# A change to a kernel

A Trainium2 kernel in raw Bass for eight cores. Each change is traced through the code before it is run; then its result is given, and at the end why.

## The inputs

From the reference program:

~~~python
kernel_name = 'mk_seq_preln_d1_jaxref_1024_af4056'
def setup_inputs(seed: int = 0):
    np.random.seed(seed)
    _w = jnp.asarray
    def _L0_attn_setup():
        import jax, jax.numpy as jnp
        import numpy as np
        import math
        HIDDEN = 1024
        HEADS = 16
        HEAD = HIDDEN // HEADS
        B, N = (2, 2048)
        NEG_INF = -10000.0
        key = jax.random.key(seed)
        k1, k2, k3, k4, k5 = jax.random.split(key, 5)
        s = 1.0 / math.sqrt(HIDDEN)
        return {'encodings': jax.random.normal(k1, (B, N, HIDDEN), dtype=jnp.float32), 'attn_w': jax.random.uniform(k2, (3 * HIDDEN, HIDDEN), minval=-s, maxval=s, dtype=jnp.float32), 'attn_b': jax.random.uniform(k3, (3 * HIDDEN,), minval=-s, maxval=s, dtype=jnp.float32), 'out_w': jax.random.uniform(k4, (HIDDEN, HIDDEN), minval=-s, maxval=s, dtype=jnp.float32), 'out_b': jax.random.uniform(k5, (HIDDEN,), minval=-s, maxval=s, dtype=jnp.float32)}
    _L0_attn_in = _L0_attn_setup()
    def _L0_ffn_setup():
        import jax, jax.numpy as jnp
        import numpy as np
        D_MODEL = 1024
        M = 64
        INNER = 16
        key = jax.random.key(seed)
        ks = jax.random.split(key, 9)
        def init(k, shape, fan_in):
            bound = 1.0 / np.sqrt(fan_in)
            return jax.random.uniform(k, shape, jnp.float32, -bound, bound)
        x = jax.random.normal(ks[0], (16, 4096, D_MODEL), dtype=jnp.float32)
        Win = init(ks[1], (D_MODEL, M), D_MODEL)
        bin_ = init(ks[2], (M,), D_MODEL)
        W1 = init(ks[3], (M, INNER), 1)
        b1 = init(ks[4], (M, INNER), 1)
        W2 = init(ks[5], (M, INNER), INNER)
        b2 = init(ks[6], (M,), INNER)
        Wout = init(ks[7], (M, D_MODEL), M)
        bout = init(ks[8], (D_MODEL,), M)
        return {'x': x, 'Win': Win, 'bin_': bin_, 'W1': W1, 'b1': b1, 'W2': W2, 'b2': b2, 'Wout': Wout, 'bout': bout}
    _L0_ffn_in = _L0_ffn_setup()
    _d = {
        "L0_attn_encodings": _L0_attn_in["encodings"],
        "L0_attn_attn_w": _L0_attn_in["attn_w"],
        "L0_attn_attn_b": _L0_attn_in["attn_b"],
        "L0_attn_out_w": _L0_attn_in["out_w"],
        "L0_attn_out_b": _L0_attn_in["out_b"],
        "L0_ffn_Win": _L0_ffn_in["Win"],
        "L0_ffn_bin_": _L0_ffn_in["bin_"],
        "L0_ffn_W1": _L0_ffn_in["W1"],
        "L0_ffn_b1": _L0_ffn_in["b1"],
        "L0_ffn_W2": _L0_ffn_in["W2"],
        "L0_ffn_b2": _L0_ffn_in["b2"],
        "L0_ffn_Wout": _L0_ffn_in["Wout"],
        "L0_ffn_bout": _L0_ffn_in["bout"],
    }
    _x0 = _d["L0_attn_encodings"]
    _d["L0_attn_encodings"] = jax.random.normal(jax.random.fold_in(jax.random.key(seed), 1), (32, 2048, 1024), dtype=_x0.dtype)
    del _x0
    return _d
~~~

## The kernel

This version passes the check below. Parts that the changes do not touch are left out, as marked.

~~~python
import numpy as np
import ml_dtypes
import concourse.bass as bass
import concourse.mybir as mybir
from concourse.bass_utils import run_bass_kernel_spmd
from contextlib import ExitStack
from collections import namedtuple
F32 = mybir.dt.float32
BF16 = mybir.dt.bfloat16
AF = mybir.ActivationFunctionType
ALU = mybir.AluOpType
NSEQ = 4
T = 2048
D = 1024
NH = 16
NP = 8
NG = 4
QB = 512
Step = namedtuple("Step", "kind i a b c0 c1")
PSF_KINDS = ("QK", "V", "OP", "SC", "FC", "WO", "BR")
def rounds_of(i):
    nkt = 4 * (i % NG + 1)
    return [(i, h, k0, k0 == 0, k0 + 4 == nkt) for h in range(NH) for k0 in range(0, nkt, 4)]
def slot_place(diag, j):
    if not diag:
        return (0, 0, 512), (512, 0, 512)
    return ((0, 0, 512), (512, 128, 384)) if j == 0 else ((256, 256, 256), (512, 384, 128))
def tokens(i, nst):
    epi, nx = i - 1, i + 1
    has_n, has_e = nx < nst, 0 <= epi < nst
    C, H = [], []
    def chain(kind, st, a=0, b=0, side=()):
        C.append((kind, st, a, b, 0, list(side)))
    def after(n, *side):
        C[min(n, len(C) - 1)][5].extend(side)
    if i == 0:
        for u in (1, 2, 3):
            for k in range(2):
                chain("QK", 0, u, k)
        for t in range(4):
            chain("V", 0, t, 1)
        for u in (4, 5, 6, 7):
            for k in range(2):
                chain("QK", 0, u, k)
        lead = len(C)
    elif i < nst:
        for t in range(4):
            chain("V", i, t, 1)
        for k in range(2):
            chain("QK", i, 7, k)
        lead = len(C)
    else:
        lead = 0
    op0 = len(C)
    if has_e:
        for t in range(4):
            for r in range(2):
                chain("OP", epi, t, r)
    if has_n:
        for u in range(3):
            for k in range(2):
                chain("QK", nx, u, k)
    if has_n:
        for t in range(2):
            chain("V", nx, t, 0)
    sc = len(C)
    if has_e:
        chain("SC", epi)
    if has_n:
        for t in range(2, 4):
            chain("V", nx, t, 0)
        for k in range(2):
            chain("QK", nx, 3, k)
    if has_e:
        chain("FC", epi)
        for t in range(4):
            for r in range(2):
                H.append(("WO", epi, t, r, len(C) + (t if has_n else 0), []))
    if has_n:
        for u in range(4, 7):
            for k in range(2):
                chain("QK", nx, u, k)
    if i == 0:
        for r in range(2):
            chain("BR", 0, r, 0)
    def first_half(st, at):
        after(at, ("LS", st, 0, 0), ("LS", st, 0, 1))
        after(at + 2, ("LR", st, 0, 0))
        after(at + 3, ("LN", st, 0, 0), ("LX", st, 2, 0))
        after(at + 4, ("LN", st, 0, 1), ("LX", st, 3, 0))
    if has_n:
# ... lines 92 to 98 left out
        for t in (2, 3):
            after(lead + 2 if has_e else lead - 1, ("LN", nx, 0, t), ("T1", nx, t, 0))
        if nx + 1 < nst:
            after(lead + 5, ("LX", nx + 1, 0, 0), ("LX", nx + 1, 1, 0))
            first_half(nx + 1, len(C) - 6)
    if has_e:
        for t in range(4):
            after((1, 2, lead, lead + 1)[t] if has_n else 0, ("LXR", epi, t, 0))
            for h in range(2):
                after(max(lead - 1, 0) + 2 * t + h if has_n else 0, ("XB", epi, t, h))
            after(op0 + 2 * t + 1, ("LS", epi, 1, t))
        after(op0 + 5, ("LR", epi, 1, 0))
        after(op0 + 6, ("LN", epi, 1, 0), ("T2", epi, 0, 0), ("LN", epi, 1, 1), ("T2", epi, 1, 0))
        after(min(op0 + 9, sc - 1), ("LR", epi, 1, 1))
        after(min(op0 + 10, sc - 1), ("LN", epi, 1, 2), ("T2", epi, 2, 0), ("LN", epi, 1, 3), ("T2", epi, 3, 0))
        for j in range(8):
            after(sc + (j // 2 if has_n else 0), ("RE", epi, j, 0))
    return C, H
PART = 2
MM_US = 0.216
SLOTS = (2, 2, 2, 2)
EVEN = (1, 1, 0.5, 0.5)
def round_us(r):
    even = EVEN[r[0] % NG]
    if r[4]:
        return 0.576, 10 * 0.029, 1.20 + even * 0.642
    return 0.688, 16 * 0.029, 1.842
def plan(nst):
    out = []
    def add(kind, i, a=0, b=0, c0=0, c1=8):
        out.append(Step(kind, i, a, b, c0, c1))
    def put(tok, c0=0, c1=8):
        kind, st, a, b, _, side = tok
        add(kind, st, a, b, c0, c1)
        if c1 == 8:
            for k in side:
                add(*k)
# ... lines 136 to 153 left out
    for i in range(nst + 1):
        C, H = tokens(i, nst)
# ... lines 156 to 161 left out
        def take_short():
            nonlocal nh, spent
            if nh < len(H) and H[nh][4] <= nc_:
                put(H[nh])
                nh += 1
                spent += MM_US
                return True
            return False
        def take_part():
            nonlocal nc_, at, spent
            if nc_ >= len(C):
                return False
            put(C[nc_], at, at + PART)
            spent += PART * MM_US
            at += PART
            if at == 8:
                nc_, at = nc_ + 1, 0
            return True
# ... lines 180 to 204 left out
class Waiter:
    def __init__(self, engine):
        self.engine = engine
        self.seen = {}
    def wait_ge(self, sem, value):
        if value > self.seen.get(sem.num, 0):
            self.engine.wait_ge(sem, value)
            self.seen[sem.num] = value
def build_program(nseq=NSEQ):
    nc = bass.Bass(target_bir_lowering=False, dynamic_dma_scratch_size=2048)
    def din(name, shape, dt=F32):
        return nc.dram_tensor(name, shape, dt, kind="ExternalInput").ap()
    x_h = din("x", [nseq, T, D])
    out_h = nc.dram_tensor("out", [nseq, T, D], F32, kind="ExternalOutput").ap()
    wqk_h = din("wqk_p", [NP, 128, 2048])
    wv_h = din("wv_r", [2, 128, 4096])
    ow_h = din("ow_r", [2, 128, 4096])
    bqk_h = din("bqk", [128, 16])
    bv_h = din("bv_t", [128, 8])
    ob_h = din("ob_row", [1, D])
    win_h = din("win2", [D, 128])
# ... lines 226 to 229 left out
    fmat_h = din("fmat", [D, 64])
    wout_h = din("wout_aug", [65, D])
    tril_h = din("tril", [128, 128], BF16)
    nst = nseq * NG
    steps = plan(nst)
    rounds = [r for i in range(nst) for r in rounds_of(i)]
    with ExitStack() as st:
        def sb(name, shape, dt):
            return st.enter_context(nc.sbuf_tensor(name, shape, dt))
        s_wqk = sb("s_wqk", [128, NP * 2048], BF16)
        s_wv = sb("s_wv", [128, 2 * 4096], BF16)
        s_ow = sb("s_ow", [128, 2 * 4096], BF16)
        s_win = sb("s_win", [128, 8 * 128], BF16)
        s_fmat = sb("s_fmat", [128, 8 * 64], BF16)
        s_wout = sb("s_wout", [65, 1024], BF16)
        s_k = sb("s_k", [128, NP * T], BF16)
        s_v = sb("s_v", [128, 16 * NH * 65], BF16)
        s_q = sb("s_q", [128, NP * QB], BF16)
        s_qx = sb("s_qx", [128, NP * QB], BF16)
        s_kst = [sb(f"s_kst{k}", [128, QB], BF16) for k in range(2)]
        s_xlnT = sb("s_xlnT", [128, 8 * QB], BF16)
        s_ct = [sb(f"s_ct{i}", [128, 8 * QB], BF16) for i in range(2)]
        s_probs = [sb(f"s_probs{i}", [128, 1024], BF16) for i in range(4)]
        s_xl = [sb(f"s_xl{i}", [128, 1024], F32) for i in range(2)]
        s_xr = [sb(f"s_xr{i}", [128, 1024], F32) for i in range(4)]
        s_xln = [[sb(f"s_xln{i}{k}", [128, 1024], BF16) for k in range(2)] for i in range(2)]
        s_combn = [sb(f"s_combn{k}", [128, 512], BF16) for k in range(2)]
        s_g = sb("s_g", [65, 512], BF16)
        s_s = s_xln[1][1][:, :].bitcast(F32)
        s_ob = sb("s_ob", [128, 1024], BF16)
        s_tril = sb("s_tril", [128, 128], BF16)
        s_bqk = sb("s_bqk", [128, 16], F32)
        s_w1 = sb("s_w1", [128, 8], F32)
        s_b1 = sb("s_b1", [128, 8], F32)
        s_bin = sb("s_bin", [128, 1], F32)
        s_b2 = sb("s_b2", [64, 1], F32)
        s_eps = sb("s_eps", [128, 1], F32)
        s_st = [sb(f"s_st{i}", [128, 48], F32) for i in range(2)]
        s_mv = [sb(f"s_mv{i}", [128, 8], F32) for i in range(2)]
        s_rs = [sb(f"s_rs{i}", [128, 4], F32) for i in range(2)]
        s_rc = [sb(f"s_rc{k}", [128, 4], F32) for k in range(2)]
        psS = st.enter_context(nc.psum_tensor("psS", [128, 3072], F32))
        psO = st.enter_context(nc.psum_tensor("psO", [128, 512], F32))
        psF0 = st.enter_context(nc.psum_tensor("psF", [128, 512], F32))
        psF = [psF0[:, :], psS[:, 2048:2560], psS[:, 2560:3072]]
        ones = s_xr[0][:, 512:1024].bitcast(BF16)
        bvb = s_xr[0][:, :].bitcast(BF16)
        obr = s_xr[1][:, :].bitcast(BF16)
        bank, nth, ended, used = {}, {}, [-3, -2, -1], [0, 0, 0]
        slot, after_exp, after_chain, chain_exp = {}, {}, {}, {}
        slot_used, slot_exp = [-3, -2, -1], [0, 0, 0]
        third, open_ = False, set()
        for pos, s in enumerate(steps):
            if s.kind == "S":
                third = SLOTS[s.i % NG] == 3
                for j in range(2):
                    ring = [k for k in range(3) if k < 2 or (third and not open_ & {1, 2})]
                    k = min(ring, key=lambda r: slot_used[r])
                    slot[s.a, j], after_exp[s.a, j] = k, slot_exp[k]
                    after_chain[s.a, j] = used[1:] if k == 2 else (0, 0)
                    slot_used[k], slot_exp[k] = 2 * pos + j, 2 * s.a + j + 1
            elif s.kind in PSF_KINDS:
                key = s[:4]
                if s.c0 == 0:
                    f = min([b for b in range(1 if third else 3) if b not in open_], key=lambda b: ended[b])
                    bank[key], nth[key] = f, used[f]
                    chain_exp[key] = slot_exp[2] if f else 0
                    used[f] += 1
                    open_.add(f)
                if s.c1 == 8:
                    ended[bank[key]] = pos
                    open_.discard(bank[key])
        masks_before, m_ = [], 0
        for r in rounds:
            masks_before.append(m_)
            m_ += 2 if r[4] else 0
        def on_act(s):
            return s.kind in ("QK", "V") and s.i % NG in (1, 2) and s.i > 0
        def sem(name):
            return st.enter_context(nc.semaphore(name))
        full = [sem(f"psF{f}_full") for f in range(3)]
        free = [sem(f"psF{f}_free") for f in range(3)]
        scored, expd, masked = sem("scored"), sem("expd"), sem("masked")
        attended, recipd, normed = sem("attended"), sem("recipd"), sem("normed")
        stat = [sem(f"stat{k}") for k in range(2)]
        mean = [sem(f"mean{k}") for k in range(2)]
        lnd = [sem(f"lnvar{k}") for k in range(2)]
        rstd = [sem(f"rstd{k}") for k in range(2)]
        xlnd = [sem(f"xln{k}") for k in range(2)]
        relud, biased = sem("relud"), sem("biased")
        xt_in = [sem(f"xlnT_from{k}") for k in range(2)]
        x2t_in = [sem(f"x2lnT_from{k}") for k in range(2)]
        ct_in = [sem(f"ct_from{k}") for k in range(2)]
        q_in = [sem(f"q_from{k}") for k in range(2)]
        k_in = [sem(f"k_from{k}") for k in range(2)]
        consts, init = sem("consts_in"), sem("init_done")
        ld_xl = [sem(f"xl{t}_in") for t in range(2)]
        ld_xr = [sem(f"xr{t}_in") for t in range(4)]
        stored = [sem(f"out{t}_stored") for t in range(4)]
        ld_wqk = [sem(f"wqk{u}_in") for u in range(NP)]
        ld_wv = [sem(f"wv{r}_in") for r in range(2)]
        ld_ow = [sem(f"ow{r}_in") for r in range(2)]
        ld_ffn, ld_row = sem("ffn_in"), sem("bias_rows_in")
        blk = st.enter_context(nc.Block())
        def tok0(i):
            return divmod(i, NG)[0], divmod(i, NG)[1] * QB
        def token_cols(buf, t):
            return buf[:, :].rearrange("p (c t) -> p c t", c=8)[:, :, t * 128:(t + 1) * 128]
        def psum_ready(w, key):
            w.wait_ge(full[bank[key]], nth[key] + 1)
        def out_of_psum(w, key):
            w.wait_ge(free[bank[key]], nth[key] + 1)
        def x_source(i, t):
            return (s_xr[t], ld_xr[t], 16) if i == 0 and t >= 2 else (
                s_xl[t % 2], ld_xl[t % 2], 16 * (1 if i == 0 else 2 * i + t // 2))
        def sync(e):
            w = Waiter(e)
            for s in steps:
# ... lines 348 to 356 left out
                elif s.kind == "LXR":
# ... lines 358 to 365 left out
                    sq, o = tok0(i)
                    e.dma_start(s_xr[t][:, :], x_h[sq, o + t * 128:o + (t + 1) * 128, :]).then_inc(ld_xr[t], 16)
                elif s.kind == "T1":
                    w.wait_ge(xlnd[0], 4 * i + t + 1)
                    if i:
                        for q in range(4):
                            psum_ready(w, ("V", i - 1, q, 1))
                        for k in range(2):
                            psum_ready(w, ("QK", i - 1, 7, k))
                    e.dma_start_transpose(token_cols(s_xlnT, t), s_xln[0][t % 2][:, :]).then_inc(xt_in[t % 2], 16)
                elif s.kind == "T2":
                    w.wait_ge(xlnd[1], 4 * i + t + 1)
                    for r in range(2):
                        psum_ready(w, ("OP", i, t, r))
                    e.dma_start_transpose(token_cols(s_ct[i % 2], t),
                                          s_xln[1][t % 2][:, :]).then_inc(x2t_in[t % 2], 16)
                elif s.kind == "CT":
                    unit = i * NP + t
# ... lines 384 to 389 left out
                elif s.kind == "QK" and s.c1 == 8:
                    u = s.a
                    out_of_psum(w, s[:4])
                    if s.b:
                        src = s_kst[u % 2][:, :].rearrange("p (m e t) -> p m e t", m=2, e=2)
                        o = u * T + (i % NG) * QB
                        dst = s_k[:, o:o + QB].rearrange("p (m h t) -> p m h t", m=2, h=2)
                        for hd in range(2):
                            for par in range(2):
                                e.dma_start(dst[64 * par:64 * par + 64, :, hd, :],
                                            src[64 * hd:64 * hd + 64, :, par, :]).then_inc(k_in[u % 2], 16)
                    else:
                        c = slice(u * QB, (u + 1) * QB)
                        e.dma_start(s_qx[0:64, c], s_q[64:128, c]).then_inc(q_in[u % 2], 16)
                        e.dma_start(s_qx[64:128, c], s_q[0:64, c]).then_inc(q_in[u % 2], 16)
                elif s.kind == "WO" and s.b == 1:
                    out_of_psum(w, ("WO", i, t, 0))
                    out_of_psum(w, ("WO", i, t, 1))
                    sq, o = tok0(i)
                    e.dma_start(out_h[sq, o + t * 128:o + (t + 1) * 128, :], s_xr[t][:, :]).then_inc(stored[t], 16)
            for t in range(4):
                w.wait_ge(stored[t], 16 * nst)
        def tensor(e):
            w = Waiter(e)
            def chain(s, f, lhs, rhs, rows=128):
                for c in range(s.c0, s.c1):
                    mm = e.matmul(psF[f][0:rows, :], lhs(c), rhs(c), start=c == 0, stop=c == 7,
                                  skip_group_check=True)
                    if c == 7:
                        mm.then_inc(full[f], 1)
            for s in steps:
                i, a, b = s.i, s.a, s.b
                if s.kind in PSF_KINDS:
                    key = s[:4]
                    f = bank[key]
                    if s.c0 == 0:
                        if nth[key]:
                            w.wait_ge(free[f], nth[key])
                        if chain_exp[key]:
                            w.wait_ge(expd, chain_exp[key])
                if s.kind == "S":
                    _, h, k0, _, diag = rounds[a]
                    u, hd = divmod(h, 2)
                    w.wait_ge(q_in[u % 2], 32 * (4 * i + u // 2 + 1))
                    w.wait_ge(k_in[u % 2], 64 * (4 * i + u // 2 + 1))
                    for j in range(2):
                        if after_exp[a, j]:
                            w.wait_ge(expd, after_exp[a, j])
                        for k in range(2):
                            if after_chain[a, j][k]:
                                w.wait_ge(free[k + 1], after_chain[a, j][k])
                        ko = u * T + (k0 + 2 * j + hd) * 128
                        for half in range(2):
                            col, q0, nq = slot_place(diag, j)[half]
# ... lines 444 to 446 left out
                            mm = e.matmul(psS[:, o:o + nq], s_k[lo:lo + 64, ko:ko + 128],
                                          q[lo:lo + 64, u * QB + q0:u * QB + q0 + nq],
                                          start=True, stop=True, skip_group_check=True)
                        mm.then_inc(scored, 1)
                elif s.kind == "A":
                    _, h, k0, first, last = rounds[a]
                    head = i * NH + h
                    if first:
                        w.wait_ge(init, 1)
                        if head:
                            w.wait_ge(normed, head)
                        for t in range(4):
                            out_of_psum(w, ("V", i, t, h // 8))
                    for j in range(2):
# ... lines 461 to 464 left out
                        P = s_probs[(a % 2) * 2 + j]
                        for half in range(2):
                            kt = k0 + 2 * j + half
                            col, q0, _ = slot_place(last, j)[half]
                            for t in range(q0 // 128, 4):
                                o = col + t * 128 - q0
                                mm = e.matmul(psO[:, t * 65:(t + 1) * 65], P[:, o:o + 128],
                                              s_v[:, (kt * NH + h) * 65:(kt * NH + h + 1) * 65],
                                              start=first and j == 0 and half == 0 and t == 0,
                                              stop=last and j == 1 and half == 1, skip_group_check=True)
                    mm.then_inc(attended, 1)
                elif s.kind == "QK":
                    if i == 0 and s.c0 == 0:
                        w.wait_ge(ld_wqk[a], 16)
                    for k in range(2):
                        w.wait_ge(xt_in[k], 32 * (i + 1))
                    o = a * 2048 + b * 128
                    chain(s, f, lambda c: s_wqk[:, o + c * 256:o + c * 256 + 128],
                          lambda c: s_xlnT[:, c * QB:(c + 1) * QB])
                elif s.kind == "V":
                    if i == 0 and s.c0 == 0:
                        w.wait_ge(ld_wv[b], 16)
                    w.wait_ge(xt_in[a % 2], 32 * i + 16 * (a // 2 + 1))
                    chain(s, f, lambda c: s_xlnT[:, c * QB + a * 128:c * QB + (a + 1) * 128],
                          lambda c: s_wv[:, b * 4096 + c * 512:b * 4096 + (c + 1) * 512])
                elif s.kind == "OP":
                    for k in range(2):
                        w.wait_ge(ct_in[k], 64 * (i + 1))
                    ct = s_ct[i % 2]
                    chain(s, f, lambda c: ct[:, c * QB + a * 128:c * QB + (a + 1) * 128],
                          lambda c: s_ow[:, b * 4096 + c * 512:b * 4096 + (c + 1) * 512])
                elif s.kind == "SC":
                    for k in range(2):
                        w.wait_ge(x2t_in[k], 32 * (i + 1))
                    w.wait_ge(ld_ffn, 48)
                    ct = s_ct[i % 2]
                    chain(s, f, lambda c: s_win[:, c * 128:(c + 1) * 128],
                          lambda c: ct[:, c * QB:(c + 1) * QB])
                elif s.kind == "FC":
                    w.wait_ge(relud, 8 * (i + 1))
                    ct = s_ct[i % 2]
                    chain(s, f, lambda c: s_fmat[:, c * 64:(c + 1) * 64],
                          lambda c: ct[:, c * QB:(c + 1) * QB], rows=64)
                elif s.kind == "WO":
                    out_of_psum(w, ("FC", i, 0, 0))
                    e.matmul(psF[f], s_g[0:65, a * 128:(a + 1) * 128], s_wout[0:65, b * 512:(b + 1) * 512],
                             start=True, stop=True, skip_group_check=True).then_inc(full[f], 1)
                elif s.kind == "BR":
                    w.wait_ge(ld_ow[a], 16)
                    w.wait_ge(ld_row, 32)
                    w.wait_ge(init, 1)
                    for c in range(s.c0, s.c1):
                        e.matmul(psF[f], bvb[:, c:c + 1].broadcast_to([128, 128]),
                                 s_ow[:, a * 4096 + c * 512:a * 4096 + (c + 1) * 512],
                                 start=c == 0, stop=False, skip_group_check=True)
                    if s.c1 == 8:
                        e.matmul(psF[f], ones[0:1, 0:128], obr[0:1, a * 512:(a + 1) * 512],
                                 start=False, stop=True, skip_group_check=True).then_inc(full[f], 1)
        def evacuate(e, w, s):
            i, a, b = s.i, s.a, s.b
            key = s[:4]
            f = bank[key]
            act = on_act(s)
            if s.kind == "QK":
                dst = s_kst[a % 2][:, :] if b else s_q[:, a * QB:(a + 1) * QB]
                if b and 4 * i + a // 2:
                    w.wait_ge(k_in[a % 2], 64 * (4 * i + a // 2))
                bias = s_bqk[:, a + 8 * b:a + 8 * b + 1]
                w.wait_ge(consts, 16 * 6)
                psum_ready(w, key)
                if act:
                    e.activation(dst, psF[f], AF.Identity, bias=bias).then_inc(free[f], 1)
                else:
                    e.tensor_scalar(dst, psF[f], bias, None, ALU.add).then_inc(free[f], 1)
                return
            tt = (i % NG) * 4 + a
            dst = s_v[:, (tt * NH + 8 * b) * 65:(tt * NH + 8 * b + 8) * 65].rearrange(
                "p (h l) -> p h l", l=65)[:, :, 0:64]
            src = psF[f].rearrange("p (h l) -> p h l", l=64)
            psum_ready(w, key)
            if act:
                e.copy(dst, src).then_inc(free[f], 1)
            else:
                e.tensor_copy(dst, src).then_inc(free[f], 1)
        def vector(e):
            w = Waiter(e)
            e.memset(s_eps[:, :], 1e-5)
            e.memset(s_g[64:65, :], 1.0)
            e.memset(ones[0:1, 0:128], 1.0)
            e.memset(s_v[:, :].rearrange("p (t l) -> p t l", l=65)[:, :, 64:65], 1.0).then_inc(init, 1)
            nstat = [0, 0]
            for s in steps:
# ... lines 557 to 573 left out
                elif s.kind == "LS":
# ... lines 575 to 579 left out
                    for h in range(2):
                        if a:
                            out_of_psum(w, ("OP", i, b, h))
                        e.bn_stats(s_st[a][:, b * 12 + h * 6:b * 12 + h * 6 + 6],
                                   src[:, h * 512:(h + 1) * 512]).then_inc(stat[a], 1)
                        nstat[a] += 1
                    w.wait_ge(stat[a], nstat[a])
                    e.bn_aggr(s_mv[a][:, b * 2:b * 2 + 2], s_st[a][:, b * 12:b * 12 + 12]).then_inc(mean[a], 1)
                elif s.kind == "LN":
# ... lines 589 to 591 left out
                    if a and i:
                        w.wait_ge(relud, 8 * i)
                    if i or b >= 2:
                        w.wait_ge(done, 32 * i + 16 * (b // 2))
# ... lines 596 to 603 left out
                elif s.kind in ("QK", "V"):
                    if not on_act(s):
                        evacuate(e, w, s)
                elif s.kind == "OP" or s.kind == "WO":
                    xr = s_xr[a][:, b * 512:(b + 1) * 512]
                    w.wait_ge(biased, 8 * i + 2 * a + b + 1)
                    psum_ready(w, key)
                    e.tensor_tensor(xr, psF[bank[key]], xr, ALU.add).then_inc(free[bank[key]], 1)
                elif s.kind == "SC":
                    if i:
                        w.wait_ge(relud, 8 * i)
                    w.wait_ge(consts, 16 * 6)
                    psum_ready(w, key)
                    e.tensor_scalar(s_s, psF[bank[key]], s_bin[:, 0:1], None,
                                    ALU.add).then_inc(free[bank[key]], 1)
                elif s.kind == "FC":
                    if i:
                        psum_ready(w, ("WO", i - 1, 3, 1))
                        psum_ready(w, ("WO", i - 1, 3, 0))
                    psum_ready(w, key)
                    e.tensor_scalar(s_g[0:64, :], psF[bank[key]][0:64, :], s_b2[:, 0:1], None,
                                    ALU.add).then_inc(free[bank[key]], 1)
                elif s.kind == "BR":
                    psum_ready(w, key)
                    e.tensor_copy(s_ob[:, a * 512:(a + 1) * 512],
                                  psF[bank[key]]).then_inc(free[bank[key]], 1)
        def scalar(e):
            w = Waiter(e)
            for dst, src in ((s_tril, tril_h), (s_bqk, bqk_h), (s_w1, w1_h), (s_b1, b1_h), (s_bin, bin_h),
                             (s_b2, b2_h)):
                e.dma_start(dst[:, :], src).then_inc(consts, 16)
            for s in steps:
                i, a, b = s.i, s.a, s.b
                if s.kind == "S":
                    diag = rounds[a][4]
                    for j in range(2):
                        c0, c1 = (0, 1024) if not diag else (0, 896) if j == 0 else (256, 640)
                        if a >= 2:
                            w.wait_ge(attended, a - 1)
                        w.wait_ge(scored, 2 * a + j + 1)
                        o = slot[a, j] * 1024
                        e.activation(s_probs[(a % 2) * 2 + j][:, c0:c1], psS[:, o + c0:o + c1], AF.Exp, bias=0.0,
                                     scale=0.125).then_inc(expd, 1)
                elif s.kind == "LR":
                    w.wait_ge(init, 1)
                    w.wait_ge(mean[a], 4 * i + 2 * b + 2)
                    var = s_mv[a][:, b * 4:b * 4 + 4].rearrange("p (j k) -> p j k", k=2)[:, :, 1:2]
                    rs = s_rs[a][:, 2 * b:2 * b + 2]
                    e.activation(rs.unsqueeze(2), var, AF.Ln, bias=s_eps[:, 0:1]).then_inc(lnd[a], 1)
                    w.wait_ge(lnd[a], 2 * i + b + 1)
                    e.activation(rs, rs, AF.Exp, scale=-0.5).then_inc(rstd[a], 1)
                elif s.kind == "RE":
                    out_of_psum(w, ("SC", i, 0, 0))
                    w.wait_ge(consts, 16 * 6)
                    e.activation(s_ct[i % 2][:, a * QB:(a + 1) * QB], s_s, AF.Relu,
                                 bias=s_b1[:, a:a + 1], scale=s_w1[:, a:a + 1]).then_inc(relud, 1)
                elif s.kind in ("QK", "V") and s.c1 == 8 and on_act(s):
                    evacuate(e, w, s)
        def gpsimd(e):
            w = Waiter(e)
            def wqk(u):
                e.dma_start(s_wqk[:, u * 2048:(u + 1) * 2048], wqk_h[u]).then_inc(ld_wqk[u], 16)
            def wv(r):
                e.dma_start(s_wv[:, r * 4096:(r + 1) * 4096], wv_h[r]).then_inc(ld_wv[r], 16)
            wqk(0)
            wv(0)
            for k in range(2):
                w.wait_ge(xt_in[k], 32)
            for u in range(1, 4):
                wqk(u)
            wv(1)
            for u in range(4, 8):
                wqk(u)
            for r in range(2):
                e.dma_start(s_ow[:, r * 4096:(r + 1) * 4096], ow_h[r]).then_inc(ld_ow[r], 16)
            e.dma_start(s_win[:, :].rearrange("p (c f) -> p c f", c=8),
                        win_h.rearrange("(c p) f -> p c f", c=8)).then_inc(ld_ffn, 16)
            e.dma_start(s_fmat[:, :].rearrange("p (c f) -> p c f", c=8),
                        fmat_h.rearrange("(c p) f -> p c f", c=8)).then_inc(ld_ffn, 16)
            e.dma_start(s_wout[:, :], wout_h).then_inc(ld_ffn, 16)
            e.dma_start(bvb[:, 0:8], bv_h).then_inc(ld_row, 16)
            e.dma_start(obr[0:1, 0:1024], ob_h).then_inc(ld_row, 16)
            w.wait_ge(consts, 16 * 6)
            for s in steps:
                i, a, b = s.i, s.a, s.b
                if s.kind == "S":
                    if not rounds[a][4]:
                        continue
                    for j in range(2):
                        c0, step = (0, 512) if j == 0 else (256, 256)
                        dg = s_probs[(a % 2) * 2 + j][:, c0:c0 + 2 * step].rearrange(
                            "p (h c) -> p h c", h=2)[:, :, 0:128]
                        tri = s_tril[:, :].unsqueeze(1).broadcast_to([128, 2, 128])
                        w.wait_ge(expd, 2 * a + j + 1)
                        e.tensor_tensor(dg, dg, tri, ALU.mult).then_inc(masked, 1)
                elif s.kind == "XB":
                    for r in range(2):
                        out_of_psum(w, ("BR", 0, r, 0))
                    w.wait_ge(ld_xr[a], 16 * (i + 1 + (a >= 2)))
                    c = slice(b * 512, (b + 1) * 512)
                    e.tensor_tensor(s_xr[a][:, c], s_xr[a][:, c], s_ob[:, c], ALU.add).then_inc(biased, 1)
        blk.sync(sync)
# ... lines 706 to 731 left out
    def by_half(w):
        return np.ascontiguousarray(
            w.reshape(8, 128, 2, 512).transpose(2, 1, 0, 3).reshape(2, 128, 4096))
    bqk = np.ascontiguousarray(
        np.concatenate([ab[q_rows].reshape(8, 128), ab[k_rows].reshape(8, 128)], axis=0).T)
    def halves(w):
        return np.ascontiguousarray(
            np.concatenate([w[:, 0::2], w[:, 1::2]], axis=0).astype(np.float32))
# ... lines 740 to 742 left out
        for par in range(2):
# ... lines 744 to 758 left out
def kernel(**inputs):
    x = np.asarray(inputs["L0_attn_encodings"])
    shared = prep_inputs(inputs)
    nc = build_program(NSEQ)
    in_maps = []
    for core in range(8):
        m = dict(shared)
        m["x"] = np.ascontiguousarray(x[core * NSEQ:(core + 1) * NSEQ])
        in_maps.append(m)
    res = run_bass_kernel_spmd(nc, in_maps, core_ids=list(range(8)))
    return np.concatenate([r["out"] for r in res.results], axis=0)
~~~

## The check

Each version is built for the chip and then run in the instruction-level simulator with its race detector on. The run must end, and the outputs must be finite and agree with the reference within bounds. A version can fail by a data race, a semaphore race, a deadlock, NaN or inf, wrong values, a read of memory that it has not written, or a refusal by the build. The simulator fills memory that was never written with NaN and refuses most reads of bytes that still belong to an earlier tile.

## Change 1, to the kernel above

~~~diff
--- before.py
+++ after.py
@@ -34,12 +34,12 @@
     def after(n, *side):
         C[min(n, len(C) - 1)][5].extend(side)
     if i == 0:
-        for u in (1, 2, 3):
+        for u in (1, 2, 3, 4):
             for k in range(2):
                 chain("QK", 0, u, k)
         for t in range(4):
             chain("V", 0, t, 1)
-        for u in (4, 5, 6, 7):
+        for u in (5, 6, 7):
             for k in range(2):
                 chain("QK", 0, u, k)
         lead = len(C)
@@ -56,22 +56,32 @@
         for t in range(4):
             for r in range(2):
                 chain("OP", epi, t, r)
+    if i == 0:
+        for t in range(4):
+            chain("V", nx, t, 0)
     if has_n:
         for u in range(3):
             for k in range(2):
                 chain("QK", nx, u, k)
-    if has_n:
+    if has_n and has_e:
         for t in range(2):
             chain("V", nx, t, 0)
     sc = len(C)
-    if has_e:
+    if i == nst:
+        for g in range(2):
+            chain("SC", epi, g)
+            chain("FC", epi, g)
+            for t in (2 * g, 2 * g + 1):
+                for r in range(2):
+                    H.append(("WO", epi, t, r, len(C), []))
+    elif has_e:
         chain("SC", epi)
     if has_n:
-        for t in range(2, 4):
+        for t in range(2 if has_e else 4, 4):
             chain("V", nx, t, 0)
         for k in range(2):
             chain("QK", nx, 3, k)
-    if has_e:
+    if has_e and i < nst:
         chain("FC", epi)
         for t in range(4):
             for r in range(2):
@@ -107,6 +117,15 @@
             for h in range(2):
                 after(max(lead - 1, 0) + 2 * t + h if has_n else 0, ("XB", epi, t, h))
             after(op0 + 2 * t + 1, ("LS", epi, 1, t))
+    if i == nst:
+        for t in (1, 3):
+            after(op0 + 2 * t + 1, ("LR", epi, 1, t // 2))
+            for q in (t - 1, t):
+                after(op0 + 2 * t + 1, ("LN", epi, 1, q), ("T2", epi, q, 0))
+        for g in range(2):
+            for j in range(8):
+                after(sc + 2 * g, ("RE", epi, j, g))
+    elif has_e:
         after(op0 + 5, ("LR", epi, 1, 0))
         after(op0 + 6, ("LN", epi, 1, 0), ("T2", epi, 0, 0), ("LN", epi, 1, 1), ("T2", epi, 1, 0))
         after(min(op0 + 9, sc - 1), ("LR", epi, 1, 1))
@@ -116,7 +135,7 @@
     return C, H
 PART = 2
 MM_US = 0.216
-SLOTS = (2, 2, 2, 2)
+SLOTS = (2, 2, 2, 3)
 EVEN = (1, 1, 0.5, 0.5)
 def round_us(r):
     even = EVEN[r[0] % NG]
@@ -255,7 +274,7 @@
         s_xln = [[sb(f"s_xln{i}{k}", [128, 1024], BF16) for k in range(2)] for i in range(2)]
         s_combn = [sb(f"s_combn{k}", [128, 512], BF16) for k in range(2)]
         s_g = sb("s_g", [65, 512], BF16)
-        s_s = s_xln[1][1][:, :].bitcast(F32)
+        s_s = [s_xln[1][1][:, :].bitcast(F32) for _ in range(nst - 1)] + [s_xln[0][1][:, :].bitcast(F32)]
         s_ob = sb("s_ob", [128, 1024], BF16)
         s_tril = sb("s_tril", [128, 128], BF16)
         s_bqk = sb("s_bqk", [128, 16], F32)
@@ -264,6 +283,7 @@
         s_bin = sb("s_bin", [128, 1], F32)
         s_b2 = sb("s_b2", [64, 1], F32)
         s_eps = sb("s_eps", [128, 1], F32)
+        s_warm = sb("s_warm", [128, 1], F32)
         s_st = [sb(f"s_st{i}", [128, 48], F32) for i in range(2)]
         s_mv = [sb(f"s_mv{i}", [128, 8], F32) for i in range(2)]
         s_rs = [sb(f"s_rs{i}", [128, 4], F32) for i in range(2)]
@@ -290,6 +310,8 @@
                     slot_used[k], slot_exp[k] = 2 * pos + j, 2 * s.a + j + 1
             elif s.kind in PSF_KINDS:
                 key = s[:4]
+                if s.kind in ("OP", "SC", "FC", "WO") and s.i == nst - 1:
+                    third = False
                 if s.c0 == 0:
                     f = min([b for b in range(1 if third else 3) if b not in open_], key=lambda b: ended[b])
                     bank[key], nth[key] = f, used[f]
@@ -320,8 +342,8 @@
         xt_in = [sem(f"xlnT_from{k}") for k in range(2)]
         x2t_in = [sem(f"x2lnT_from{k}") for k in range(2)]
         ct_in = [sem(f"ct_from{k}") for k in range(2)]
-        q_in = [sem(f"q_from{k}") for k in range(2)]
-        k_in = [sem(f"k_from{k}") for k in range(2)]
+        q_in = [sem(f"q{u}_in") for u in range(NP)]
+        k_in = [sem(f"k{u}_in") for u in range(NP)]
         consts, init = sem("consts_in"), sem("init_done")
         ld_xl = [sem(f"xl{t}_in") for t in range(2)]
         ld_xr = [sem(f"xr{t}_in") for t in range(4)]
@@ -331,6 +353,13 @@
         ld_ow = [sem(f"ow{r}_in") for r in range(2)]
         ld_ffn, ld_row = sem("ffn_in"), sem("bias_rows_in")
         blk = st.enter_context(nc.Block())
+        def passes(i):
+            return 2 if i == nst - 1 else 1
+        def pass_tokens(i, g):
+            n = QB // passes(i)
+            return slice(g * n, (g + 1) * n)
+        def relus(i, g):
+            return 8 * (i + g + 1)
         def tok0(i):
             return divmod(i, NG)[0], divmod(i, NG)[1] * QB
         def token_cols(buf, t):
@@ -397,11 +426,11 @@
                         for hd in range(2):
                             for par in range(2):
                                 e.dma_start(dst[64 * par:64 * par + 64, :, hd, :],
-                                            src[64 * hd:64 * hd + 64, :, par, :]).then_inc(k_in[u % 2], 16)
+                                            src[64 * hd:64 * hd + 64, :, par, :]).then_inc(k_in[u], 16)
                     else:
                         c = slice(u * QB, (u + 1) * QB)
-                        e.dma_start(s_qx[0:64, c], s_q[64:128, c]).then_inc(q_in[u % 2], 16)
-                        e.dma_start(s_qx[64:128, c], s_q[0:64, c]).then_inc(q_in[u % 2], 16)
+                        e.dma_start(s_qx[0:64, c], s_q[64:128, c]).then_inc(q_in[u], 16)
+                        e.dma_start(s_qx[64:128, c], s_q[0:64, c]).then_inc(q_in[u], 16)
                 elif s.kind == "WO" and s.b == 1:
                     out_of_psum(w, ("WO", i, t, 0))
                     out_of_psum(w, ("WO", i, t, 1))
@@ -413,7 +442,8 @@
             w = Waiter(e)
             def chain(s, f, lhs, rhs, rows=128):
                 for c in range(s.c0, s.c1):
-                    mm = e.matmul(psF[f][0:rows, :], lhs(c), rhs(c), start=c == 0, stop=c == 7,
+                    mv = rhs(c)
+                    mm = e.matmul(psF[f][0:rows, 0:mv.shape[-1]], lhs(c), mv, start=c == 0, stop=c == 7,
                                   skip_group_check=True)
                     if c == 7:
                         mm.then_inc(full[f], 1)
@@ -430,8 +460,8 @@
                 if s.kind == "S":
                     _, h, k0, _, diag = rounds[a]
                     u, hd = divmod(h, 2)
-                    w.wait_ge(q_in[u % 2], 32 * (4 * i + u // 2 + 1))
-                    w.wait_ge(k_in[u % 2], 64 * (4 * i + u // 2 + 1))
+                    w.wait_ge(q_in[u], 32 * (i + 1))
+                    w.wait_ge(k_in[u], 64 * (i + 1))
                     for j in range(2):
                         if after_exp[a, j]:
                             w.wait_ge(expd, after_exp[a, j])
@@ -483,7 +513,7 @@
                           lambda c: s_xlnT[:, c * QB:(c + 1) * QB])
                 elif s.kind == "V":
                     if i == 0 and s.c0 == 0:
-                        w.wait_ge(ld_wv[b], 16)
+                        w.wait_ge(ld_wv[b], 32)
                     w.wait_ge(xt_in[a % 2], 32 * i + 16 * (a // 2 + 1))
                     chain(s, f, lambda c: s_xlnT[:, c * QB + a * 128:c * QB + (a + 1) * 128],
                           lambda c: s_wv[:, b * 4096 + c * 512:b * 4096 + (c + 1) * 512])
@@ -495,22 +525,20 @@
                           lambda c: s_ow[:, b * 4096 + c * 512:b * 4096 + (c + 1) * 512])
                 elif s.kind == "SC":
                     for k in range(2):
-                        w.wait_ge(x2t_in[k], 32 * (i + 1))
+                        w.wait_ge(x2t_in[k], 32 * i + (32 if passes(i) == 1 else 16 * (a + 1)))
                     w.wait_ge(ld_ffn, 48)
-                    ct = s_ct[i % 2]
-                    chain(s, f, lambda c: s_win[:, c * 128:(c + 1) * 128],
-                          lambda c: ct[:, c * QB:(c + 1) * QB])
+                    ct = s_ct[i % 2][:, :].rearrange("p (c t) -> p c t", c=8)[:, :, pass_tokens(i, a)]
+                    chain(s, f, lambda c: s_win[:, c * 128:(c + 1) * 128], lambda c: ct[:, c, :])
                 elif s.kind == "FC":
-                    w.wait_ge(relud, 8 * (i + 1))
-                    ct = s_ct[i % 2]
-                    chain(s, f, lambda c: s_fmat[:, c * 64:(c + 1) * 64],
-                          lambda c: ct[:, c * QB:(c + 1) * QB], rows=64)
+                    w.wait_ge(relud, relus(i, a))
+                    ct = s_ct[i % 2][:, :].rearrange("p (c t) -> p c t", c=8)[:, :, pass_tokens(i, a)]
+                    chain(s, f, lambda c: s_fmat[:, c * 64:(c + 1) * 64], lambda c: ct[:, c, :], rows=64)
                 elif s.kind == "WO":
-                    out_of_psum(w, ("FC", i, 0, 0))
+                    out_of_psum(w, ("FC", i, a * passes(i) // 4, 0))
                     e.matmul(psF[f], s_g[0:65, a * 128:(a + 1) * 128], s_wout[0:65, b * 512:(b + 1) * 512],
                              start=True, stop=True, skip_group_check=True).then_inc(full[f], 1)
                 elif s.kind == "BR":
-                    w.wait_ge(ld_ow[a], 16)
+                    w.wait_ge(ld_ow[a], 32)
                     w.wait_ge(ld_row, 32)
                     w.wait_ge(init, 1)
                     for c in range(s.c0, s.c1):
@@ -527,8 +555,8 @@
             act = on_act(s)
             if s.kind == "QK":
                 dst = s_kst[a % 2][:, :] if b else s_q[:, a * QB:(a + 1) * QB]
-                if b and 4 * i + a // 2:
-                    w.wait_ge(k_in[a % 2], 64 * (4 * i + a // 2))
+                if b and (i or a >= 2):
+                    w.wait_ge(k_in[(a - 2) % NP], 64 * (i if a < 2 else i + 1))
                 bias = s_bqk[:, a + 8 * b:a + 8 * b + 1]
                 w.wait_ge(consts, 16 * 6)
                 psum_ready(w, key)
@@ -614,14 +642,16 @@
                         w.wait_ge(relud, 8 * i)
                     w.wait_ge(consts, 16 * 6)
                     psum_ready(w, key)
-                    e.tensor_scalar(s_s, psF[bank[key]], s_bin[:, 0:1], None,
+                    tk = pass_tokens(i, a)
+                    e.tensor_scalar(s_s[i][:, tk], psF[bank[key]][:, 0:tk.stop - tk.start], s_bin[:, 0:1], None,
                                     ALU.add).then_inc(free[bank[key]], 1)
                 elif s.kind == "FC":
-                    if i:
+                    if i and a == 0:
                         psum_ready(w, ("WO", i - 1, 3, 1))
                         psum_ready(w, ("WO", i - 1, 3, 0))
                     psum_ready(w, key)
-                    e.tensor_scalar(s_g[0:64, :], psF[bank[key]][0:64, :], s_b2[:, 0:1], None,
+                    tk = pass_tokens(i, a)
+                    e.tensor_scalar(s_g[0:64, tk], psF[bank[key]][0:64, 0:tk.stop - tk.start], s_b2[:, 0:1], None,
                                     ALU.add).then_inc(free[bank[key]], 1)
                 elif s.kind == "BR":
                     psum_ready(w, key)
@@ -632,6 +662,8 @@
             for dst, src in ((s_tril, tril_h), (s_bqk, bqk_h), (s_w1, w1_h), (s_b1, b1_h), (s_bin, bin_h),
                              (s_b2, b2_h)):
                 e.dma_start(dst[:, :], src).then_inc(consts, 16)
+            w.wait_ge(init, 1)
+            e.activation(s_warm[:, :], s_eps[:, 0:1], AF.Exp)
             for s in steps:
                 i, a, b = s.i, s.a, s.b
                 if s.kind == "S":
@@ -653,9 +685,10 @@
                     w.wait_ge(lnd[a], 2 * i + b + 1)
                     e.activation(rs, rs, AF.Exp, scale=-0.5).then_inc(rstd[a], 1)
                 elif s.kind == "RE":
-                    out_of_psum(w, ("SC", i, 0, 0))
+                    out_of_psum(w, ("SC", i, b, 0))
                     w.wait_ge(consts, 16 * 6)
-                    e.activation(s_ct[i % 2][:, a * QB:(a + 1) * QB], s_s, AF.Relu,
+                    tk = pass_tokens(i, b)
+                    e.activation(s_ct[i % 2][:, a * QB + tk.start:a * QB + tk.stop], s_s[i][:, tk], AF.Relu,
                                  bias=s_b1[:, a:a + 1], scale=s_w1[:, a:a + 1]).then_inc(relud, 1)
                 elif s.kind in ("QK", "V") and s.c1 == 8 and on_act(s):
                     evacuate(e, w, s)
@@ -663,26 +696,40 @@
             w = Waiter(e)
             def wqk(u):
                 e.dma_start(s_wqk[:, u * 2048:(u + 1) * 2048], wqk_h[u]).then_inc(ld_wqk[u], 16)
-            def wv(r):
-                e.dma_start(s_wv[:, r * 4096:(r + 1) * 4096], wv_h[r]).then_inc(ld_wv[r], 16)
+            def wv_part(r, k):
+                c = slice(r * 4096 + k * 2048, r * 4096 + (k + 1) * 2048)
+                e.dma_start(s_wv[:, c], wv_h[r][:, k * 2048:(k + 1) * 2048]).then_inc(ld_wv[r], 16)
+            def ow_part(r, k):
+                c = slice(r * 4096 + k * 2048, r * 4096 + (k + 1) * 2048)
+                e.dma_start(s_ow[:, c], ow_h[r][:, k * 2048:(k + 1) * 2048]).then_inc(ld_ow[r], 16)
+            def late_weights(h):
+                if h < 2:
+                    wqk(3 + h)
+                elif h < 4:
+                    wv_part(1, h - 2)
+                elif h < 7:
+                    wqk(h + 1)
+                elif h < 11:
+                    ow_part((h - 7) // 2, (h - 7) % 2)
+                elif h == 11:
+                    e.dma_start(bvb[:, 0:8], bv_h).then_inc(ld_row, 16)
+                    e.dma_start(obr[0:1, 0:1024], ob_h).then_inc(ld_row, 16)
+                    e.dma_start(s_win[:, :].rearrange("p (c f) -> p c f", c=8),
+                                win_h.rearrange("(c p) f -> p c f", c=8)).then_inc(ld_ffn, 16)
+                elif h == 12:
+                    e.dma_start(s_fmat[:, :].rearrange("p (c f) -> p c f", c=8),
+                                fmat_h.rearrange("(c p) f -> p c f", c=8)).then_inc(ld_ffn, 16)
+                    e.dma_start(s_wout[:, :], wout_h).then_inc(ld_ffn, 16)
+            w.wait_ge(ld_xr[2], 16)
             wqk(0)
-            wv(0)
             for k in range(2):
                 w.wait_ge(xt_in[k], 32)
-            for u in range(1, 4):
-                wqk(u)
-            wv(1)
-            for u in range(4, 8):
-                wqk(u)
-            for r in range(2):
-                e.dma_start(s_ow[:, r * 4096:(r + 1) * 4096], ow_h[r]).then_inc(ld_ow[r], 16)
-            e.dma_start(s_win[:, :].rearrange("p (c f) -> p c f", c=8),
-                        win_h.rearrange("(c p) f -> p c f", c=8)).then_inc(ld_ffn, 16)
-            e.dma_start(s_fmat[:, :].rearrange("p (c f) -> p c f", c=8),
-                        fmat_h.rearrange("(c p) f -> p c f", c=8)).then_inc(ld_ffn, 16)
-            e.dma_start(s_wout[:, :], wout_h).then_inc(ld_ffn, 16)
-            e.dma_start(bvb[:, 0:8], bv_h).then_inc(ld_row, 16)
-            e.dma_start(obr[0:1, 0:1024], ob_h).then_inc(ld_row, 16)
+            wv_part(0, 0)
+            wv_part(0, 1)
+            w.wait_ge(k_in[0], 64)
+            w.wait_ge(q_in[0], 32)
+            wqk(1)
+            wqk(2)
             w.wait_ge(consts, 16 * 6)
             for s in steps:
                 i, a, b = s.i, s.a, s.b
@@ -696,6 +743,8 @@
                         tri = s_tril[:, :].unsqueeze(1).broadcast_to([128, 2, 128])
                         w.wait_ge(expd, 2 * a + j + 1)
                         e.tensor_tensor(dg, dg, tri, ALU.mult).then_inc(masked, 1)
+                    if i == 0:
+                        late_weights(rounds[a][1])
                 elif s.kind == "XB":
                     for r in range(2):
                         out_of_psum(w, ("BR", 0, r, 0))
~~~

### Trace

1. The diff, hunk by hunk.
- `tokens`: QK u=4 precedes V b=1 in stage 0; V(1,t,0) moves ahead of QK(1,0..2).
- `tokens`, i == nst: SC and FC split into two passes g; WO thresholds, LR/LN/T2 and RE sides replaced.
- `SLOTS` becomes (2,2,2,3); `third = False` for the last stage's epilogue.
- `s_s` is a list; its last entry aliases `s_xln[0][1]`. `s_warm` is new.
- `q_in`, `k_in`: one semaphore per u instead of per parity.
- `passes`, `pass_tokens`, `relus`; SC, FC, WO, RE indexing; matmul width from `mv.shape[-1]`.
- `ld_wv`, `ld_ow` wait for 32; weights come in halves through `late_weights`; gpsimd start waits.
- ScalarE warm-up Exp.

2. Stage 0 order. C is QK1–4 (0–7), V b=1 (8–11), QK5–7 (12–17), so `lead` stays 18. Then V(1,·,0) takes 18–21, QK(1,0..2) 22–27, QK(1,3) 28–29, QK(1,4..6) 30–35, BR 36–37. Chain counts needed before heads 2, 4, 6, 8, 10 are 2, 4, 6, 12, 14, as before. Does V(1,t,0) find its input? It waits `xt_in[a % 2]` at 32+16 or 32+32. T1(1,2) and T1(1,3) sit at `lead - 1` = 17, earlier. T1 itself waits on V(0,q,1) and QK(0,7,k), at most index 17. The sides in lines 92 to 98 are left out, but the old chain 18 was QK(1,0), which needed all four transposes. Closed.

3. Late weights: can TensorE wait on a load that gpsimd issues only behind a later S? All 16 stage 0 rounds have nkt = 4, so every one is diagonal and the `continue` is not taken. wqk(3) follows mask h=0, wqk(4) h=1, V b=1 halves h=2 and 3, wqk(5..7) h=4..6, ow h=7..10, rows and win h=11, fmat and wout h=12. QK3 must therefore follow S(0), V(0,·,1) S(3), QK5 S(4), QK7 S(6), BR S(11). Spreading 38 chains over 16 rounds at about 2.4 each puts index 4 in round 1, index 8 in round 3, index 12 in round 5, index 16 in round 6, BR in round 15. The pacing lines of `plan` are partly left out; the estimate leaves each load behind an S already issued.

4. Gpsimd start: `ld_xr[2]` at 16 comes from sync's stage 0 load. wqk(0), then xt_in at 32 (no weight needed), then wv(0) in two halves, then k_in[0] at 64 and q_in[0] at 32. These need only QK(0,0) and ScalarE's constants, so wqk(1) and wqk(2) follow without a cycle. `ld_wv` gets 2×16 = 32, `ld_ow` 32, `ld_row` 32, `ld_ffn` 16+32 = 48. Each wait is the full sum.

5. Per-u semaphores. K issues four DMAs of 16 per u and stage: 64(i+1). Q issues two: 32(i+1). S asks exactly these. `s_kst[a % 2]` was last used by a−2; for a=0 that is u=6 of the previous stage, count 64·i; for a=2 it is u=0, 64(i+1). At i=0, a=0,1 skip. Can the next stage's increment satisfy a wait early? QK(i+1,u) follows S(i) on TensorE, which already waited for the full count. Semaphores total about 72 of the 256 on the core, of which some are reserved.

6. Three score slots in stages 3, 7, 11, 15. Slot 2 is psS columns 2048–3071, the banks of psF[1] and psF[2]. S into it waits `free[1]`, `free[2]` at `used[1:]`, and `open_ & {1, 2}` bars it while a chain is open there. A later chain on f=1 or 2 waits `expd` at `slot_exp[2]`. That exp needs `attended` a−1, from an A earlier on TensorE for the usual one-round lookahead. Within `third`, chains use bank 0 only, and each `free[0]` wait names an earlier step.
Can the list of free banks be empty? A C chain open in bank 0 and a WO put between its parts would leave `min([])`. C chains are sequential, so only `take_short` at a nonzero `at` does this; its callers are in the left-out lines of `plan`. The printed lines neither show nor exclude it, so it remains a risk.

7. `third = False` at OP(nst−1): this is in tokens(15+1), after all rounds, so no later S uses slot 2; `chain_exp` covers the last exps. Closed.

8. Final epilogue. C is OP 0–7, SC0 8, FC0 9, SC1 10, FC1 11. At chain 3: LS 1 was appended first, then LR 0, LN 0, T2 0, LN 1, T2 1; at chain 7 the same for 2 and 3. T2 on token block t waits both OP(t) results, and OP 2,3 read other columns. SC0 waits `x2t_in[k]` at 32·15+16, reached by T2 0 and T2 1; SC1 at 32·15+32. LN b≥2 asks 32i+16 before reusing its buffer.

9. `s_s[15]` on `s_xln[0][1]`: does a transpose still read it? T1(15,3) reads it last; TensorE waited `xt_in[1]` at 32·16 for QK(15), and SC's `full` comes later on that queue, so VectorE's write is ordered. The old alias would have met LN 3, hence the move. RE g writes s_ct tokens 0–255 or 256–511 after SC g left PSUM; SC1 reads the other half. `relus` is 8·16 and 8·17, matching two sets of eight. WO a maps to FC a//2 when passes is 2, 0 otherwise. FC1 writes s_g columns 256–511 while WO 0,1 read 0–255. FC0 alone waits for the old WO, and FC1 follows on the same engine.

10. Shapes and new operands. `ct[:, c, :]` is [128,256] or [128,512], output width equal, at most one bank; evacuation reads the same width. All other `rhs` are 512 wide. The warm-up reads `s_eps` after `init`; nothing reads `s_warm`. VectorE's memset of s_eps precedes the one that raises init, as LR also relies on.

11. Space. In KiB: wqk 32, wv 16, ow 16, win 2, fmat 1, wout 2, k 32, v 32.5, q and qx 16, kst 2, xlnT 8, ct 16, probs 8, xl 8, xr 16, xln 8, combn 2, g 1, ob 2 = 220.5, or 225,792 bytes. Small tensors add about 908, giving 226,700. Against 224 KiB less the 2,048-byte scratch, about 227,200, a few hundred bytes remain; s_warm's 4 bytes, or 32 if padded, fit.

12. Weighing. No printed line gives a certain failure. The riskiest new access is slot 2 over the chain banks, closed by the `after_chain` and `chain_exp` waits; the unseen caller of `take_short` and the pacing of late weights remain small risks. The forecast is a pass.

Verdict before the run: it passes the check (chance of passing: 77 in 100).

### Result

The version passed the check. It also gave the right result on a Trainium2 chip.

## Why change 1 passed

A near version failed with a data race:

~~~text
RaceCondition: Single-core race (core 0)
WRITE(s_xln11) without proper synchronization with prior op WRITE(s_xln11) which is DVE instruction #1627, but this WRITE is only synchronized with DVE instructions through #1624.
Prior Instruction I-28604 : DVE TensorScalarPtr out=[dt.bfloat16@s_xln11_set:[[1024, 128], [1, 512]]] in=[dt.float32@s_xr3_set:[[1024, 128], [1, 512]], dt.float32@s_mv1_set+6:[[8, 128], [1, 1]], dt.float32@s_rs1_set+3:[[4, 128], [1, 1]]] op0=AluOpType.subtract reverse0=False op1=AluOpType.mult reverse1=False apply_transpose=False is_tensor_scalar_addr=False is_scalar_tensor_tensor=False is_tensor_tensor_scan=False negate_second_output=False 
[cut]
~~~

From that version to this one:

~~~diff
--- before.py
+++ after.py
@@ -275,5 +275,5 @@
         s_combn = [sb(f"s_combn{k}", [128, 512], BF16) for k in range(2)]
         s_g = sb("s_g", [65, 512], BF16)
-        s_s = s_xln[1][1][:, :].bitcast(F32)
+        s_s = [s_xln[1][1][:, :].bitcast(F32) for _ in range(nst - 1)] + [s_xln[0][1][:, :].bitcast(F32)]
         s_ob = sb("s_ob", [128, 1024], BF16)
         s_tril = sb("s_tril", [128, 128], BF16)
@@ -644,5 +644,5 @@
                     psum_ready(w, key)
                     tk = pass_tokens(i, a)
-                    e.tensor_scalar(s_s[:, tk], psF[bank[key]][:, 0:tk.stop - tk.start], s_bin[:, 0:1], None,
+                    e.tensor_scalar(s_s[i][:, tk], psF[bank[key]][:, 0:tk.stop - tk.start], s_bin[:, 0:1], None,
                                     ALU.add).then_inc(free[bank[key]], 1)
                 elif s.kind == "FC":
@@ -689,5 +689,5 @@
                     w.wait_ge(consts, 16 * 6)
                     tk = pass_tokens(i, b)
-                    e.activation(s_ct[i % 2][:, a * QB + tk.start:a * QB + tk.stop], s_s[:, tk], AF.Relu,
+                    e.activation(s_ct[i % 2][:, a * QB + tk.start:a * QB + tk.stop], s_s[i][:, tk], AF.Relu,
                                  bias=s_b1[:, a:a + 1], scale=s_w1[:, a:a + 1]).then_inc(relud, 1)
                 elif s.kind in ("QK", "V") and s.c1 == 8 and on_act(s):
~~~

The place most exposed is the last stage's split score pass. `16 * (a + 1)` lets SC pass 0 start once transposes T2 0 and T2 1 have landed, while LN 3 may still be writing `s_xln[1][1]` and T2 3 may not yet have read it.

The near version kept `s_s` on that buffer. Its message names a write of s_xln11 after DVE #1627. That prior instruction takes `s_xr3`, `s_mv1_set+6` and `s_rs1_set+3`, so it is LN for token block 3. The second write was synchronized only through #1624; the cut text does not name it, but #1627 wrote bf16 columns 0 to 511, the same bytes as the float32 columns 0 to 255 that SC pass 0's `tensor_scalar` writes, and the repair moves the score writes off that buffer in the last stage. The message's rule is that two writes need an ordering, even when both are on VectorE.

In earlier stages `passes(i)` is 1, and SC waits for 32·(i+1) on both `x2t_in` semaphores. Every T2, and hence every LN, is then done before SC's result reaches VectorE.

This version puts the last entry on `s_xln[0][1]`. Its last reader is T1(15,3). QK(15) waits for `xt_in` at 32·16 = 512 on TensorE, before SC on the same queue, so `psum_ready` orders the write. The message and code decide this. No chip run of the near version is shown.

The trace in hindsight. The forecast was right. Step 9 decided it: it closed `s_s[15]` through `xt_in[1]` at 512 and said "The old alias would have met LN 3", which the near version's message confirms. Recounted: 38 chains in stage 0, 72 semaphores, 226,700 bytes with a few hundred left before `s_warm`.

Step 3's pacing was an estimate, and step 6's empty bank list rested on left-out lines of `plan`; the build and run settle both for this plan. Step 7's "after all rounds" also leans on `plan`. The chip run gave the right result, but that alone does not show the absence of a race.

To carry over. When one pass is split so that its first half waits for fewer transposes, check each scratch alias against the writers and readers that the shortened wait no longer covers.
